# A change to a kernel

A Trainium2 kernel in raw Bass. Each change is traced through the code before it is run; then its result is given, and at the end why.

## The inputs

From the reference program:

~~~python
kernel_name = 'mk_dlrm_tower_d1_rec_r8_1a6e3d'
~~~

The reference program's inputs, by name, type and shape:

~~~text
r_dense_x: float32 [2048, 128]
ids: int32 [2048, 26]
tbl_0: float32 [1250, 128]
tbl_1: float32 [1250, 128]
tbl_2: float32 [1000, 128]
tbl_3: float32 [1000, 128]
tbl_4: float32 [1000, 128]
tbl_5: float32 [1000, 128]
tbl_6: float32 [1250, 128]
tbl_7: float32 [125000, 128]
tbl_8: float32 [12500, 128]
tbl_9: float32 [1000, 128]
tbl_10: float32 [1250, 128]
tbl_11: float32 [12500, 128]
tbl_12: float32 [1000, 128]
tbl_13: float32 [1250, 128]
tbl_14: float32 [12500, 128]
tbl_15: float32 [1250, 128]
tbl_16: float32 [12500, 128]
tbl_17: float32 [1000, 128]
tbl_18: float32 [12500, 128]
tbl_19: float32 [12500, 128]
tbl_20: float32 [12500, 128]
tbl_21: float32 [1000, 128]
tbl_22: float32 [1250, 128]
tbl_23: float32 [1250, 128]
tbl_24: float32 [1000, 128]
tbl_25: float32 [1000, 128]
W_top1: float32 [479, 512]
b_top1: float32 [512]
W_top2: float32 [512, 256]
b_top2: float32 [256]
W_top3: float32 [256, 1]
~~~

## The kernel

This version passes the check below.

~~~python
import concourse.bass as bass
from concourse import mybir
from contextlib import ExitStack
import math
def diagonals(features):
    wide = features - 1
    half = wide // 2
    short = (half - 1) // 3
    split = 2 * short + 1
    first = [1, short + 1, split + 1]
    rest = [(half + 1, 0, half), (split, 0, half), (split, half, half)]
    return [[(n * wide, first[c] + n, 0, wide) for n in range(short)] + [(short * wide, *rest[c])] for c in range(3)]
def pairs(features):
    out = []
    for chunk in diagonals(features):
        for _, d, first, rows in chunk:
            for i in range(first, first + rows):
                a, b = i, i + d
                if b >= features:
                    a, b = i + 1, b - features
                out.append((min(a, b), max(a, b)))
    return out
def dlrm_tower_kernel(nc, x_t, ids_g, ids_h, gathered, held, often, w1, b1, w2, b2, w3, out):
    fp32 = mybir.dt.float32
    f32r = mybir.dt.float32r
    i32 = mybir.dt.int32
    u32 = mybir.dt.uint32
    ALU = mybir.AluOpType
    ACT = mybir.ActivationFunctionType
    UC = x_t.shape[1]
    UNITS, NH = ids_h.shape[0], ids_h.shape[1] // UC - 1
    D = gathered[0].shape[1]
    B = UNITS * UC
    NG = len(gathered)
    F = NG + 1 + NH
    DENSE = F - 1
    EXTRA = NH
    TILE = 128
    UNIT = UC // TILE
    S = 4
    SIDES = 2
    PAIR = S // SIDES
    FP = -(-F // 4) * 4
    M = PAIR * FP
    SIDE = 128 // SIDES
    FR = F + 1
    ROWS_UP = SIDE * (SIDES - 1) + M
    BANK = 512
    GB = 8
    BATCHES = UC // S // GB
    HALF = BATCHES // UNIT
    GROUPS = UC // S
    PAIRS = F * (F - 1) // 2
    ZC = 3
    ZR = PAIRS // ZC
    CHUNKS = diagonals(F)
    H1, H2 = w1.shape[1], w2.shape[1]
    N1, N2 = H1 // 128, H2 // 128
    HR = held.shape[0]
    HC = held.shape[1] // (NH * D)
    EC = often.shape[1] // D
    PC = 4
    PIECES = HC // PC
    SLOTS = NH + 1
    PER_ROW = 2
    AHEAD = 2
    DIRECT = 2
    BANKS = [(f, min(4, NG - f)) for f in range(0, NG, 4)]
    NB = len(BANKS)
    RING = 3
    GRING = 2
    HOTS = 4
    OFTEN = EXTRA_UNITS
    assert UNIT == 2 and N1 == 4 and N2 == 2 and NH % PER_ROW == 0
    assert ZC * ZR == PAIRS and HR == 128 and PC * PIECES == HC and GB * M <= BANK and FR <= FP
    assert min(OFTEN, default=2) >= 1
    def is_last(j):
        return j == UNITS - 1
    def merged(*spans):
        at = [(start + (end - start) * (n + 0.5) / len(steps), m, n, step)
              for m, (steps, start, end) in enumerate(spans) for n, step in enumerate(steps)]
        return [step for *_, step in sorted(at)]
    HELD_BACK = [("l1", n) for n in range(N1)] + [("l2", n) for n in range(N2)]
    def tables_of(i):
        return list(range(NH)) + ([EXTRA] if i in OFTEN else [])
    def pieces_of(o):
        chunks = EC if o == EXTRA else HC
        return [(c, min(PC, chunks - c)) for c in range(0, chunks, PC)]
    def bank_count(i, w):
        first, count = BANKS[w]
        return count - 1 if i in OFTEN and first + count == NG else count
    def hot_steps(o):
        return [("hot", (o, q)) for q in range(len(pieces_of(o)))]
    def steps(i):
        later, last = i > 0, is_last(i)
        rows = [("rows", w) for w in range(UNIT * NB)]
        tables = tables_of(i)
        gram = [("gram", b) for b in range(BATCHES)]
        z = [("z", c) for c in range(ZC)] if later else []
        whole = later and not last
        l1 = [("l1", n) for n in range(N1)] if whole else []
        l2 = [("l2", n) for n in range(N2)] + [("weigh", 0)] if whole else []
        l3 = [("l3", 0)] if whole else []
        following = [("next hot", (o, q)) for o in range(2) for q in range(PIECES)]
        end = tables[-1]
        after = {o: [] for o in tables}
        for w in range(NB):
            after[2 * w] += [rows[w]]
        after[5] += [("dense", 0)]
        after[6] += z[:1]
        after[7] += z[1:]
        if i == 0:
            after[NH - 2] += [("weights", 0)]
        if whole:
            after[end - 1] += rows[NB:NB + 1] + l1[:1] + following[:1]
            after[end] += l1[1:2] + following[1:2] + rows[NB + 1:NB + 2] + l1[2:] + rows[NB + 2:NB + 3]
        else:
            after[end] += following[:2] + rows[NB:NB + 2 if last else NB + 3]
        found = []
        for o in tables:
            found += [("held", o)]
            if o + 2 <= end:
                found += hot_steps(o + 2)
            found += after[o]
        rest = following[2:]
        if whole:
            return found + gram[:HALF] + [("parts", 0)] + rows[-1:] + rest + l2 + gram[HALF:] + l3
        if last:
            return found + gram[:HALF] + [("parts", 0)] + rows[-2:] + gram[HALF:]
        found += gram[:HALF - 1] + rows[-1:] + rest + gram[HALF - 1:HALF]
        return found + [("weights low", 0), ("parts", 0)] + gram[HALF:]
    plan = [steps(i) for i in range(UNITS)]
    def closes_bank(o):
        return o % 2 == 1 or o == EXTRA
    ring_nth = {}
    copy_nth = {}
    hot_nth = {}
    for i in range(UNITS):
        for kind, k in plan[i]:
            if kind == "rows":
                ring_nth[i, kind, k] = len(ring_nth)
                copy_nth[i, kind, k] = len(copy_nth)
            elif kind == "dense":
                copy_nth[i, kind, k] = len(copy_nth)
            elif kind == "held":
                if k % 2 == 0:
                    ring_nth[i, kind, k // 2] = len(ring_nth)
                if closes_bank(k):
                    copy_nth[i, kind, k // 2] = len(copy_nth)
                for q in range(len(pieces_of(k))):
                    hot_nth[i, k, q] = len(hot_nth)
    ring_bank = {n: bank for bank, n in ring_nth.items()}
    def pieces_by(i):
        return sum(len(pieces_of(o)) for u in range(i) for o in tables_of(u))
    def last_piece(i, o):
        return hot_nth[i, o, len(pieces_of(o)) - 1]
    ctx = ExitStack()
    with ctx:
        placed_at = {}
        def sb(name, shape, dt):
            placed_at[name] = -(-nc.sbuf_base // 32) * 32
            return ctx.enter_context(nc.sbuf_tensor(name, shape, dt))
        def sem(name):
            return ctx.enter_context(nc.semaphore(name))
        gram = sb("gram", [ROWS_UP, PAIR, F, GROUPS], fp32)
        z_h = sb("z_h", [ZR + 1, ZC, UC], f32r)
        z_l = sb("z_l", [ZR + 1, ZC, UC], f32r)
        h1_h = sb("h1_h", [128, N1, UC], f32r)
        h1_x = sb("h1_x", [128, 2, UC], fp32)
        h2 = nc.alloc_sbuf_tensor_at("h2", [128, N2, UC], fp32, offset=placed_at["z_h"])
        y = nc.alloc_sbuf_tensor_at("y", [1, UC], fp32, offset=placed_at["h1_x"])
        def raw_and_low(name, shape, raw_shape=None, raw_name=None):
            low = sb(name, shape, f32r)
            return nc.alloc_sbuf_tensor_at(raw_name or name[:-1] + "raw", raw_shape or shape, fp32,
                                           offset=placed_at[name]), low
        idx = sb("idx", [128, B // TILE, NG], i32)
        emb = sb("emb", [128, UNIT, NG, D], fp32)
        z_raw, h1_l = raw_and_low("h1_l", [128, N1, UC], [ZR, ZC, UC], "z_raw")
        dense = sb("dense", [128, UC], fp32)
        ident = sb("ident", [128, 128], fp32)
        row_ids = sb("row_ids", [HR, HC + EC], i32)
        ids_row = sb("ids_row", [128, SLOTS, UC], i32)
        hot = sb("hot", [HR, HOTS, PC, UC], f32r)
        late = {}
        late_at = placed_at["hot"]
        for name, shape, dt in (("z_raw", [ZR, ZC, UC], fp32), ("z_h", [ZR + 1, ZC, UC], f32r), ("z_l", [ZR + 1, ZC, UC], f32r),
                                ("den_h", [128, S, GROUPS], f32r), ("den_l", [128, S, GROUPS], f32r),
                                ("weigh", [128, 2, UC], fp32), ("y", [1, UC], fp32)):
            late[name] = nc.alloc_sbuf_tensor_at("late_" + name, shape, dt, offset=late_at)
            late_at += 4 * math.prod(shape[1:])
        assert late_at <= placed_at["hot"] + 4 * HOTS * PC * UC
        held_h = sb("held_h", [HR, NH, HC, D], f32r)
        held_raw, held_l = raw_and_low("held_l", [HR, NH, HC, D])
        if OFTEN:
            often_h = sb("often_h", [HR, EC, D], f32r)
            often_raw, often_l = raw_and_low("often_l", [HR, EC, D])
        feat = sb("feat", [128, UC, FP], fp32)
        den_h = sb("den_h", [128, S, GROUPS], f32r)
        den_l = sb("den_l", [128, S, GROUPS], f32r)
        w1z_h = sb("w1z_h", [ZR + 1, ZC, H1], f32r)
        w1z_raw, w1z_l = raw_and_low("w1z_l", [ZR + 1, ZC, H1])
        w1d_h = sb("w1d_h", [128, H1], f32r)
        w1d_raw, w1d_l = raw_and_low("w1d_l", [128, H1])
        w2_h = sb("w2_h", [128, N1, H2], f32r)
        w2_raw, w2_l = raw_and_low("w2_l", [128, N1, H2])
        w3_sb = sb("w3_sb", [128, N2], fp32)
        ones = sb("ones", [128, 1], fp32)
        b2_sb = sb("b2_sb", [128, N2], fp32)
        z_rows = [ZR + (c == ZC - 1) for c in range(ZC)]
        weight_parts = [tuple(w[0:z_rows[c], c, :] for w in (w1z_raw, w1z_h, w1z_l)) for c in range(ZC)]
        weight_parts += [tuple(w[:] for w in (w1d_raw, w1d_h, w1d_l))]
        weight_parts += [tuple(w[:, c:c + 2, :] for w in (w2_raw, w2_h, w2_l)) for c in range(0, N1, 2)]
        NW = len(weight_parts)
        products_dram = nc.dram_tensor("products_dram", [2, S, FR, F, GROUPS], fp32)
        def ps(name, shape):
            return ctx.enter_context(nc.psum_tensor(name, shape, fp32))
        ps_feat = ps("ps_feat", [128, RING, BANK])
        ps_gram = ps("ps_gram", [128, GRING, BANK])
        ps_mix = ps("ps_mix", [128, 2, BANK])
        ps_rows = ps("ps_rows", [128, 1, BANK])
        ps_raw = [banks[0:HR, :, :].rearrange("p n d -> p (n d)") for banks in (ps_mix, ps_gram)]
        row_nums = ps_rows[0:HR, 0, 0:HC + EC].bitcast(i32)
        first_ids_in = sem("first_ids_in")
        other_ids_in = sem("other_ids_in")
        rows_in = [[sem(f"rows_in{h}_{w}") for w in range(NB)] for h in range(UNIT)]
        ids_row_in = [sem(f"ids_row_in{p}") for p in range(NH // PER_ROW + 1)]
        dense_in = sem("dense_in")
        held_in = [sem(f"held_in{o}") for o in range(NH)]
        weights_in = sem("weights_in")
        small_in = sem("small_in")
        cleared = sem("cleared")
        numbered = sem("numbered")
        rows_numbered = sem("rows_numbered")
        held_high = sem("held_high")
        held_split = sem("held_split")
        often_in = sem("often_in")
        often_high = sem("often_high")
        often_split = sem("often_split")
        raw_copied = sem("raw_copied")
        w_high = sem("w_high")
        w_split = sem("w_split")
        hot_made = sem("hot_made")
        hot_used = sem("hot_used")
        rows_full = sem("rows_full")
        held_full = sem("held_full")
        act_out = sem("act_out")
        gram_done = sem("gram_done")
        gram_act = sem("gram_act")
        gram_stored = sem("gram_stored")
        dense_high = sem("dense_high")
        dense_low = sem("dense_low")
        z_in = [sem(f"z_in{c}") for c in range(ZC)]
        z_high = sem("z_high")
        z_low = sem("z_low")
        l1_done = sem("l1_done")
        bias_row = sem("bias_row")
        h1_high = sem("h1_high")
        h1_low = sem("h1_low")
        l2_done = sem("l2_done")
        h2_made = sem("h2_made")
        h2_last = sem("h2_last")
        first_weighed = sem("first_weighed")
        weighed = sem("weighed")
        l3_done = sem("l3_done")
        y_made = sem("y_made")
        y_out = sem("y_out")
        block = ctx.enter_context(nc.Block())
        def reached(eng, s, value):
            if value > 0:
                eng.wait_ge(s, value)
        def copied_out(eng, i, *bank):
            eng.wait_ge(act_out, copy_nth[i, *bank] + 1)
        last_bank = {("l1", 0): (ps_feat, 0), ("l1", 1): (ps_feat, 1), ("l1", 2): (ps_feat, 2), ("l1", 3): (ps_gram, 0),
                     ("l2", 0): (ps_gram, 1), ("l2", 1): (ps_mix, 1), ("l3", 0): (ps_rows, 0)}
        mix = {("l1", 0): 0, ("l1", 1): 1, ("l1", 2): 0, ("l1", 3): 1, ("l2", 0): 0, ("l2", 1): 1, ("l3", 0): 0}
        def bank_of(j, kind, k):
            bank, slot = last_bank[kind, k] if is_last(j) else (ps_mix, mix[kind, k])
            return bank[:, slot, 0:UC]
        def products_out(eng, nth):
            reached(eng, gram_act, nth + 1)
        def products_copy(i, b):
            src = ps_gram[0:ROWS_UP, (i * BATCHES + b) % GRING, 0:GB * M].rearrange("p (g s f) -> p s f g", g=GB, f=FP)[:, :, 0:F, :]
            return gram[:, :, :, b * GB:(b + 1) * GB], src
        def slot_of(i, bank):
            return ring_nth[i, *bank] % RING
        def feature_bank(i, kind, k):
            if kind == "rows":
                h, first, n = k // NB, BANKS[k % NB][0], bank_count(i, k % NB)
                src = ps_feat[:, slot_of(i, (kind, k)), 0:n * TILE].rearrange("d (f b) -> d b f", f=n)
                return src, slice(first, first + n), slice(h * TILE, (h + 1) * TILE)
            if kind == "held" and 2 * k == EXTRA:
                return ps_feat[:, slot_of(i, (kind, k)), 0:UC].unsqueeze(2), slice(NG - 1, NG), slice(0, UC)
            if kind == "held":
                src = ps_feat[:, slot_of(i, (kind, k)), 0:2 * UC].rearrange("d (f b) -> d b f", f=2)
                return src, slice(NG + 2 * k, NG + 2 * k + 2), slice(0, UC)
            return dense[:].unsqueeze(2), slice(DENSE, DENSE + 1), slice(0, UC)
        def z_of(j):
            return (late["z_raw"], late["z_h"], late["z_l"]) if is_last(j) else (z_raw, z_h, z_l)
        def dense_of(j):
            return (late["den_h"], late["den_l"]) if is_last(j) else (den_h, den_l)
        def weigh_of(j):
            return late["weigh"] if j == UNITS - 2 else h1_x
        def y_of(j):
            return late["y"] if j == UNITS - 2 else y
        def dense_cols():
            return dense[:].rearrange("d (g s) -> d s g", s=S)
        def load_table(eng, o):
            eng.dma_start(held_raw[:, o, :, :], held[:, o * HC * D:(o + 1) * HC * D].rearrange("p (c d) -> p c d", c=HC)
                          ).then_inc(held_in[o], 16)
        def store_products(eng, i, which):
            for s in which:
                side, within = divmod(s, PAIR)
                row = side * SIDE + within * FP
                eng.dma_start(products_dram[i % 2, s, :, :, :], gram[row:row + FR, within, :, :]).then_inc(gram_stored, 16)
        def load_pairs(eng, i, which):
            for c, chunk in enumerate(CHUNKS):
                for p, d, row, rows in chunk[which]:
                    at = (i % 2) * S * FR * F * GROUPS + (row * (F + 1) + d) * GROUPS
                    eng.dma_start(z_of(i)[0][p:p + rows, c, :],
                                  bass.AP(products_dram, at, [[(F + 1) * GROUPS, rows], [FR * F * GROUPS, S], [1, GROUPS]])
                                  ).then_inc(z_in[c], 16)
        @block.sync
        def _(sp):
            def weights():
                for c in range(ZC):
                    sp.dma_start(w1z_raw[0:ZR, c, :], w1[c * ZR:(c + 1) * ZR, :]).then_inc(weights_in, 16)
                sp.dma_start(w1z_raw[ZR:ZR + 1, ZC - 1, :], b1[:, :]).then_inc(weights_in, 16)
                sp.dma_start(w1d_raw[:], w1[PAIRS:PAIRS + D, :]).then_inc(weights_in, 16)
                sp.dma_start(w2_raw[:], w2.rearrange("(c p) n -> p c n", p=128)).then_inc(weights_in, 16)
                sp.dma_start(w3_sb[:], w3[:, :]).then_inc(small_in, 16)
                sp.dma_start(b2_sb[:], b2[:, :]).then_inc(small_in, 16)
            def load_dense(i):
                reached(sp, dense_low, i)
                sp.dma_start(dense[:], x_t[i * D:(i + 1) * D, :]).then_inc(dense_in, 16)
            def load_ids_rows(i, p):
                first, end = p * PER_ROW, min((p + 1) * PER_ROW, SLOTS)
                users = [u for u in range(i) if end - 1 in tables_of(u)]
                if users:
                    sp.wait_ge(hot_made, last_piece(users[-1], end - 1) + 1)
                sp.dma_start(ids_row[:, first:end, :].rearrange("q o b -> q (o b)"),
                             ids_h[i:i + 1, first * UC:end * UC].to_broadcast([128, (end - first) * UC])
                             ).then_inc(ids_row_in[p], 16)
            def products_through_dram(i):
                sp.wait_ge(gram_act, (i + 1) * BATCHES)
                store_products(sp, i, range(S // 2) if is_last(i) else range(S))
                sp.wait_ge(gram_stored, (i + 1) * S * 16)
                if is_last(i):
                    sp.wait_ge(hot_used, len(hot_nth))
                else:
                    reached(sp, l2_done, i * N2)
                load_pairs(sp, i, slice(0, 3) if is_last(i) else slice(None))
            def store_y(j):
                sp.wait_ge(y_made, j + 1)
                sp.dma_start(out[:, j * UC:(j + 1) * UC], y_of(j)[:]).then_inc(y_out, 16)
            sp.dma_start(idx[:, 0:UNIT, :], ids_g[:, 0:UNIT, :]).then_inc(first_ids_in, 16)
            load_ids_rows(0, 0)
            sp.wait_ge(held_in[0], 16)
            for o in range(AHEAD, NH):
                if o % PER_ROW == 0:
                    load_ids_rows(0, o // PER_ROW)
                load_table(sp, o)
                if o == AHEAD:
                    sp.dma_start(idx[:, UNIT:, :], ids_g[:, UNIT:, :]).then_inc(other_ids_in, 16)
            load_dense(0)
            for i in range(UNITS):
                if i == 0:
                    weights()
                    if OFTEN:
                        sp.dma_start(often_raw[:], often.rearrange("p (c d) -> p c d", c=EC)).then_inc(often_in, 16)
                if not is_last(i):
                    for p in range(NH // PER_ROW):
                        load_ids_rows(i + 1, p)
                    if i + 1 in OFTEN:
                        load_ids_rows(i + 1, NH // PER_ROW)
                    load_dense(i + 1)
                if i > 0 and not is_last(i):
                    store_y(i - 1)
                products_through_dram(i)
            store_y(UNITS - 2)
            store_y(UNITS - 1)
            sp.wait_ge(y_out, 16 * UNITS)
        @block.gpsimd
        def _(pool):
            nc.gpsimd.iota(row_ids[:, 0:HC], pattern=[[1, HC]], base=0, channel_multiplier=HC).then_inc(numbered, 1)
            nc.gpsimd.iota(row_ids[:, HC:], pattern=[[1, EC]], base=0, channel_multiplier=EC).then_inc(numbered, 1)
            pool.wait_ge(cleared, 1)
            nc.gpsimd.affine_select(out=ident[:], in_=ident[:], compare_op=ALU.not_equal, fill=1.0, base=0,
                                    pattern=[[-1, 128]], channel_multiplier=1).then_inc(numbered, 1)
            def gather(i):
                for h in range(UNIT):
                    for w, (first, _) in enumerate(BANKS):
                        count = bank_count(i, w)
                        reached(pool, rows_full, (i - 1) * UNIT * NB + h * NB + w + 1)
                        for f in range(first, first + count):
                            table = gathered[f]
                            pool.indirect_dma_start(
                                emb[:, h, f, :], None, table,
                                bass.IndirectOffsetOnAxis(
                                    ap=idx[:, i * UNIT + h, f:f + 1].bitcast(u32), axis=0),
                            ).then_inc(rows_in[h][w], 16)
            pool.wait_ge(first_ids_in, 16)
            gather(0)
            pool.wait_ge(other_ids_in, 16)
            for i in range(1, UNITS):
                gather(i)
        @block.tensor
        def _(pe):
            def bank_free(i, bank):
                nth = ring_nth[i, *bank] - RING
                if nth >= 0:
                    copied_out(pe, *ring_bank[nth])
            def rows(i, k):
                h, w = k // NB, k % NB
                first, count = BANKS[w][0], bank_count(i, w)
                bank_free(i, ("rows", k))
                pe.wait_ge(rows_in[h][w], 16 * sum(bank_count(u, w) for u in range(i + 1)))
                for f in range(count):
                    ins = nc.tensor.transpose(ps_feat[:, slot_of(i, ("rows", k)), f * TILE:(f + 1) * TILE],
                                              emb[:, h, first + f, :], ident[:])
                ins.then_inc(rows_full, 1)
            def table(i, o):
                if o % 2 == 0:
                    bank_free(i, ("held", o // 2))
                if o == EXTRA:
                    if i == min(OFTEN):
                        pe.wait_ge(often_split, 1)
                    high, low = often_h, often_l
                else:
                    if i == 0:
                        pe.wait_ge(held_split, o + 1)
                    high, low = held_h[:, o, :, :], held_l[:, o, :, :]
                dst = ps_feat[:, slot_of(i, ("held", o // 2)), (o % 2) * UC:(o % 2 + 1) * UC]
                pieces = pieces_of(o)
                for q, (first, count) in enumerate(pieces):
                    n = hot_nth[i, o, q]
                    pe.wait_ge(hot_made, n + 1)
                    for c in range(count):
                        moving = hot[:, n % HOTS, c, :]
                        ends = q == len(pieces) - 1 and c == count - 1
                        nc.tensor.matmul(dst, high[:, first + c, :], moving, start=q == 0 and c == 0, stop=False)
                        ins = nc.tensor.matmul(dst, low[:, first + c, :], moving, start=False, stop=ends)
                    ins.then_inc(hot_used, 1)
            def products(i, b):
                if b % HALF == 0:
                    if i == 0:
                        pe.wait_ge(held_split, NH)
                    h = b // HALF
                    pe.wait_ge(act_out, max(n for (u, kind, k), n in copy_nth.items()
                                            if u == i and (kind != "rows" or k // NB <= h)) + 1)
                nth = i * BATCHES + b
                products_out(pe, nth - GRING)
                for g in range(GB):
                    for side in range(SIDES):
                        b0 = (b * GB + g) * S + side * PAIR
                        two = feat[:, b0:b0 + PAIR, :].rearrange("d s f -> d (s f)")
                        ins = nc.tensor.matmul(ps_gram[side * SIDE:side * SIDE + M, nth % GRING, g * M:(g + 1) * M],
                                               two, two, start=True, stop=True)
                ins.then_inc(gram_done, 1)
            def three(w_high, w_low, v_high, v_low):
                return [(w_high, v_high), (w_high, v_low), (w_low, v_high)]
            def l2_terms(k, c):
                n = slice(k * 128, (k + 1) * 128)
                return three(w2_h[:, c, n], w2_l[:, c, n], h1_h[:, c, :], h1_l[:, c, :])
            def l1_chunk(j, k, c):
                n = slice(k * 128, (k + 1) * 128)
                if c == 0:
                    terms = three(w1d_h[:, n], w1d_l[:, n], *(part[:, :, :] for part in dense_of(j)))
                else:
                    rows = slice(0, z_rows[c - 1])
                    terms = three(w1z_h[rows, c - 1, n], w1z_l[rows, c - 1, n],
                                  *(part[rows, c - 1, :] for part in z_of(j)[1:]))
                for m, term in enumerate(terms):
                    ins = nc.tensor.matmul(bank_of(j, "l1", k), *term, start=c == 0 and m == 0,
                                           stop=c == ZC and m == 2)
                if c == ZC:
                    ins.then_inc(l1_done, 1)
            def mix_free(j, kind, k):
                if kind == "l1" and k == 0:
                    reached(pe, y_made, j)
                elif kind == "l1" and k == 1:
                    reached(pe, h2_made, j * N2)
                elif kind == "l1":
                    pe.wait_ge(h1_low, j * N1 + k - 1)
                elif kind == "l2":
                    pe.wait_ge(h1_low, j * N1 + 3 + k)
                else:
                    pe.wait_ge(h2_made, j * N2 + 1)
            def later(j, kind, k):
                if not is_last(j):
                    mix_free(j, kind, k)
                if kind == "l1":
                    if k == 0:
                        pe.wait_ge(dense_low, j + 1)
                        pe.wait_ge(w_split, NW)
                        pe.wait_ge(bias_row, 2)
                    for c in range(ZC + 1):
                        if k == 0 and c > 0:
                            pe.wait_ge(z_low, j * ZC + c)
                        l1_chunk(j, k, c)
                elif kind == "l2":
                    for c in range(N1 - 1):
                        if k == 0:
                            pe.wait_ge(h1_low, j * N1 + c + 1)
                        for m, term in enumerate(l2_terms(k, c)):
                            nc.tensor.matmul(bank_of(j, "l2", k), *term, start=c == 0 and m == 0, stop=False)
                    if k == N2 - 1:
                        pe.wait_ge(h1_low, (j + 1) * N1)
                        for other in range(N2):
                            for m, term in enumerate(l2_terms(other, N1 - 1)):
                                ins = nc.tensor.matmul(bank_of(j, "l2", other), *term, start=False, stop=m == 2)
                            ins.then_inc(l2_done, 1)
                elif kind == "l3" and is_last(j):
                    o = bank_of(j, kind, k)
                    for c in range(N2):
                        if c == 0:
                            pe.wait_ge(h2_made, j * N2 + 1)
                        else:
                            pe.wait_ge(h2_last, 1)
                        ins = nc.tensor.matmul(o[0:1, :], w3_sb[:, c:c + 1], h2[:, c, :], start=c == 0, stop=c == N2 - 1)
                    ins.then_inc(l3_done, 1)
                elif kind == "l3":
                    pe.wait_ge(weighed, j + 1)
                    nc.tensor.matmul(bank_of(j, kind, k)[0:1, :], ones[:], weigh_of(j)[:, 1, :], start=True, stop=True
                                     ).then_inc(l3_done, 1)
            def unit(i):
                for kind, k in plan[i]:
                    if kind == "rows":
                        rows(i, k)
                    elif kind == "held":
                        table(i, k)
                    elif kind == "gram":
                        products(i, k)
                    elif kind in ("l1", "l2", "l3"):
                        later(i - 1, kind, k)
            pe.wait_ge(numbered, 3)
            pe.wait_ge(cleared, 4)
            unit(0)
            pe.wait_ge(small_in, 32)
            for i in range(1, UNITS):
                unit(i)
            j = UNITS - 1
            for kind, k in HELD_BACK:
                later(j - 1, kind, k)
            products_out(pe, (j + 1) * BATCHES - 1)
            products_out(pe, (j + 1) * BATCHES - 2)
            pe.wait_ge(dense_low, j + 1)
            for n in range(N1):
                l1_chunk(j, n, 0)
            for c in range(ZC):
                pe.wait_ge(z_low, j * ZC + c + 1)
                for n in range(N1):
                    l1_chunk(j, n, c + 1)
            later(j - 1, "l3", 0)
            pe.wait_ge(h2_made, j * N2)
            for n in range(N2):
                later(j, "l2", n)
            later(j, "l3", 0)
        @block.scalar
        def _(act):
            def table_raw(o):
                if o - 2 >= DIRECT:
                    act.wait_ge(held_split, o - 1)
                act.wait_ge(held_in[o], 16)
                nc.scalar.copy(ps_raw[o % 2], held_raw[:, o, :, :].rearrange("p c d -> p (c d)")).then_inc(raw_copied, 1)
            def table_high(o):
                act.wait_ge(held_in[o], 16)
                nc.scalar.copy(held_h[:, o, :, :], held_raw[:, o, :, :]).then_inc(held_high, 1)
            def weights_high(n):
                if n == 0:
                    act.wait_ge(weights_in, 16 * (ZC + 3))
                raw, high, _ = weight_parts[n]
                nc.scalar.copy(high, raw).then_inc(w_high, 1)
            def features(i, kind, k):
                if kind == "dense":
                    act.wait_ge(dense_in, 16 * (i + 1))
                    reached(act, gram_done, i * BATCHES)
                elif kind == "rows":
                    act.wait_ge(rows_full, i * UNIT * NB + k + 1)
                else:
                    act.wait_ge(hot_used, last_piece(i, min(2 * k + 1, EXTRA)) + 1)
                src, f, b = feature_bank(i, kind, k)
                nc.scalar.copy(feat[:, b, f], src).then_inc(act_out, 1)
            def bias_ones(j):
                nc.scalar.copy(z_of(j)[1][96:ZR + 1, ZC - 1, :], ones[96:ZR + 1, :].to_broadcast([ZR + 1 - 96, UC])
                               ).then_inc(bias_row, 1)
            def dense_part(i):
                if is_last(i):
                    act.wait_ge(hot_used, len(hot_nth))
                else:
                    reached(act, l1_done, i * N1)
                nc.scalar.copy(dense_of(i)[0][:], dense_cols()).then_inc(dense_high, 1)
                if is_last(i):
                    bias_ones(i)
            def products(i, b):
                if b < 2:
                    reached(act, gram_stored, i * S * 16)
                act.wait_ge(gram_done, i * BATCHES + b + 1)
                nc.scalar.copy(*products_copy(i, b)).then_inc(gram_act, 1)
            def later(j, kind, k):
                if kind == "z":
                    act.wait_ge(z_in[k], 16 * len(CHUNKS[k]) * (j + 1))
                    if not is_last(j):
                        reached(act, l1_done, j * N1)
                        reached(act, weighed, j)
                    raw, high, _ = z_of(j)
                    nc.scalar.copy(high[0:ZR, k, :], raw[:, k, :]).then_inc(z_high, 1)
                elif kind == "l1":
                    act.wait_ge(l1_done, j * N1 + k + 1)
                    nc.scalar.activation(h1_h[:, k, :], bank_of(j, kind, k), ACT.Relu).then_inc(h1_high, 1)
                elif kind == "l2" and k == N2 - 1:
                    for n in range(1 if is_last(j) else N2):
                        act.wait_ge(l2_done, j * N2 + n + 1)
                        nc.scalar.activation(h2[:, n, :], bank_of(j, "l2", n), ACT.Relu,
                                             bias=b2_sb[:, n:n + 1]).then_inc(h2_made, 1)
            def unit(i):
                for kind, k in plan[i]:
                    if kind in ("rows", "dense"):
                        features(i, kind, k)
                    elif kind == "held" and closes_bank(k):
                        features(i, kind, k // 2)
                    elif kind == "gram":
                        products(i, k)
                    elif kind == "weights":
                        for n in range(NW):
                            weights_high(n)
                        if OFTEN:
                            act.wait_ge(often_in, 16)
                            nc.scalar.copy(often_h[:], often_raw[:]).then_inc(often_high, 1)
                    elif kind == "parts":
                        dense_part(i)
                    elif kind in ("z", "l1", "l2"):
                        later(i - 1, kind, k)
                    elif kind == "hot" and k[1] == 0 and i == 0 and k[0] + 1 < NH:
                        table_high(k[0] + 1)
                        table_raw(k[0] + 1)
            for o in range(AHEAD):
                load_table(act, o)
            act.wait_ge(cleared, 3)
            nc.scalar.copy(h1_x[:, 1, 0:1], ones[:])
            bias_ones(0)
            for o in range(3):
                table_high(o)
                if o >= DIRECT:
                    table_raw(o)
            unit(0)
            act.wait_ge(small_in, 32)
            for i in range(1, UNITS):
                unit(i)
            act.wait_ge(gram_act, UNITS * BATCHES)
            store_products(act, UNITS - 1, range(S // 2, S))
            for kind, k in HELD_BACK:
                if kind == "l1":
                    later(UNITS - 2, kind, k)
            act.wait_ge(gram_stored, UNITS * S * 16)
            load_pairs(act, UNITS - 1, slice(3, None))
            later(UNITS - 2, "l2", N2 - 1)
            for c in range(ZC):
                later(UNITS - 1, "z", c)
            for n in range(N1):
                later(UNITS - 1, "l1", n)
            later(UNITS - 1, "l2", N2 - 1)
        @block.vector
        def _(dve):
            nc.vector.memset(ident[:], 0.0).then_inc(cleared, 1)
            nc.vector.memset(ones[:], 1.0).then_inc(cleared, 1)
            nc.vector.memset(ps_gram[:], 0.0).then_inc(cleared, 1)
            nc.vector.memset(feat[:, :, F:FP], 0.0).then_inc(cleared, 1)
            def table_low(o):
                dve.wait_ge(held_high, o + 1)
                if o < DIRECT:
                    nc.vector.tensor_tensor(held_l[:, o, :, :], held_raw[:, o, :, :], held_h[:, o, :, :].bitcast(fp32),
                                            ALU.subtract).then_inc(held_split, 1)
                else:
                    dve.wait_ge(raw_copied, o - DIRECT + 1)
                    nc.vector.tensor_tensor(held_l[:, o, :, :].rearrange("p c d -> p (c d)"), ps_raw[o % 2],
                                            held_h[:, o, :, :].rearrange("p c d -> p (c d)").bitcast(fp32),
                                            ALU.subtract).then_inc(held_split, 1)
            def weights_low(n):
                dve.wait_ge(w_high, n + 1)
                raw, high, low = weight_parts[n]
                nc.vector.tensor_tensor(low, raw, high.bitcast(fp32), ALU.subtract).then_inc(w_split, 1)
            def one_hot(i, o, q):
                n = hot_nth[i, o, q]
                first, count = pieces_of(o)[q]
                if q == 0:
                    p = o // PER_ROW
                    loads = sum(end in tables_of(u) for u in range(i + 1) for end in [min(p * PER_ROW + 1, EXTRA)])
                    dve.wait_ge(ids_row_in[p], 16 * loads)
                reached(dve, hot_used, n - HOTS + 1)
                number = (HC if o == EXTRA else 0) + first
                nc.vector.tensor_tensor(hot[:, n % HOTS, 0:count, :],
                                        bass.AP(ids_row, o * UC, [[SLOTS * UC, HR], [0, count], [1, UC]]),
                                        row_nums[:, number:number + count].unsqueeze(2).to_broadcast([HR, count, UC]),
                                        ALU.is_equal).then_inc(hot_made, 1)
            def dense_part(i):
                dve.wait_ge(dense_high, i + 1)
                if i == 0 or is_last(i):
                    bias_zeros(i)
                high, low = dense_of(i)
                nc.vector.tensor_tensor(low[:], dense_cols(), high[:].bitcast(fp32), ALU.subtract
                                        ).then_inc(dense_low, 1)
            def bias_zeros(j):
                dve.wait_ge(bias_row, 3 if is_last(j) else 1)
                nc.vector.tensor_tensor(z_of(j)[2][96:ZR + 1, ZC - 1, :], ones[96:ZR + 1, :].to_broadcast([ZR + 1 - 96, UC]),
                                        z_of(j)[1][96:ZR + 1, ZC - 1, :].bitcast(fp32), ALU.subtract).then_inc(bias_row, 1)
            def weigh(j):
                dve.wait_ge(h2_made, (j + 1) * N2)
                to = weigh_of(j)
                if j < UNITS - 2:
                    reached(dve, y_out, 16 * j)
                nc.vector.tensor_scalar(to[:, 0, :], h2[:, 0, :], w3_sb[:, 0:1], None, ALU.mult
                                        ).then_inc(first_weighed, 1)
                dve.wait_ge(first_weighed, j + 1)
                nc.vector.scalar_tensor_tensor(to[:, 1, :], h2[:, 1, :], w3_sb[:, 1:2], to[:, 0, :],
                                               ALU.mult, ALU.add).then_inc(weighed, 1)
            def later(j, kind, k):
                if kind == "z":
                    dve.wait_ge(z_high, j * ZC + k + 1)
                    raw, high, low = z_of(j)
                    nc.vector.tensor_tensor(low[0:ZR, k, :], raw[:, k, :], high[0:ZR, k, :].bitcast(fp32),
                                            ALU.subtract).then_inc(z_low, 1)
                elif kind == "l1":
                    dve.wait_ge(h1_high, j * N1 + k + 1)
                    nc.vector.scalar_tensor_tensor(h1_l[:, k, :], bank_of(j, kind, k), 0.0, h1_h[:, k, :].bitcast(fp32),
                                                   ALU.max, ALU.subtract).then_inc(h1_low, 1)
                elif kind == "l2":
                    dve.wait_ge(l2_done, j * N2 + k + 1)
                    nc.vector.tensor_scalar(h2[:, k, :], bank_of(j, kind, k), b2_sb[:, k:k + 1], 0.0, ALU.add, ALU.max
                                            ).then_inc(h2_last, 1)
                elif kind == "weigh":
                    dve.wait_ge(h1_low, (j + 1) * N1)
                    weigh(j)
                elif kind == "l3":
                    dve.wait_ge(l3_done, j + 1)
                    if j == UNITS - 2:
                        dve.wait_ge(y_out, 16 * (UNITS - 2))
                    nc.vector.tensor_copy(y_of(j)[:].rearrange("o (g s) -> o s g", s=S),
                                          bank_of(j, kind, k)[0:1, :].rearrange("o (s g) -> o s g", s=S)).then_inc(y_made, 1)
            def unit(i):
                for kind, k in plan[i]:
                    if kind == "hot":
                        if i == 0 and k[1] == 0:
                            table_low(k[0])
                        one_hot(i, *k)
                    elif kind == "next hot":
                        if not is_last(i):
                            one_hot(i + 1, *k)
                    elif kind == "weights low":
                        if OFTEN:
                            dve.wait_ge(often_high, 1)
                            nc.vector.tensor_tensor(often_l[:], often_raw[:], often_h[:].bitcast(fp32), ALU.subtract
                                                    ).then_inc(often_split, 1)
                        for n in range(NW):
                            weights_low(n)
                    elif kind == "parts":
                        dense_part(i)
                    elif kind in ("z", "l1", "weigh", "l3"):
                        later(i - 1, kind, k)
            dve.wait_ge(numbered, 2)
            nc.vector.tensor_copy(row_nums, row_ids[:]).then_inc(rows_numbered, 1)
            dve.wait_ge(rows_numbered, 1)
            for o in range(2):
                for q in range(PIECES):
                    one_hot(0, o, q)
                table_low(o)
            unit(0)
            dve.wait_ge(small_in, 32)
            for i in range(1, UNITS):
                unit(i)
            for kind, k in HELD_BACK:
                if kind == "l1":
                    later(UNITS - 2, kind, k)
            for c in range(ZC):
                later(UNITS - 1, "z", c)
            later(UNITS - 2, "weigh", 0)
            for n in range(N1):
                later(UNITS - 1, "l1", n)
            later(UNITS - 1, "l2", N2 - 1)
            later(UNITS - 2, "l3", 0)
            later(UNITS - 1, "l3", 0)
SAMPLES = 256
HELD = 10
EXTRA_UNITS = (1, 3, 5, 7)
def kernel(**inputs):
    import numpy as _np
    import concourse.bacc as _bacc
    from concourse import mybir as _mybir
    from concourse.bass_utils import run_bass_kernel_spmd as _run
    lay = {name: _np.asarray(a) for name, a in inputs.items()}
    nt = lay["ids"].shape[1]
    fewest = min(lay[f"tbl_{t}"].shape[0] for t in range(nt))
    held = [t for t in range(nt) if lay[f"tbl_{t}"].shape[0] == fewest][:HELD]
    gathered = [t for t in range(nt) if t not in held]
    often = gathered[-1]
    place = gathered + held + [nt]
    row = {}
    for a in range(nt + 1):
        for b in range(a + 1, nt + 1):
            row[a, b] = len(row)
    order = [row[tuple(sorted((place[a], place[b])))] for a, b in pairs(nt + 1)]
    order += list(range(len(row), lay["W_top1"].shape[0]))
    assert sorted(order) == list(range(lay["W_top1"].shape[0]))
    lay["W_top1"] = lay["W_top1"][order]
    lay["ids_h"] = lay["ids"][:, held + [often]].reshape(-1, SAMPLES, HELD + 1).transpose(0, 2, 1).reshape(-1, (HELD + 1) * SAMPLES)
    short = -fewest % 128
    lay["often"] = _np.pad(lay[f"tbl_{often}"], ((0, -lay[f"tbl_{often}"].shape[0] % 128), (0, 0))).reshape(128, -1)
    lay["held"] = _np.concatenate([_np.pad(lay.pop(f"tbl_{t}"), ((0, short), (0, 0))).reshape(128, -1) for t in held], 1)
    lay["ids"] = lay["ids"][:, gathered].reshape(-1, 128, len(gathered)).transpose(1, 0, 2)
    dim = lay["r_dense_x"].shape[1]
    lay["dense_t"] = lay.pop("r_dense_x").reshape(-1, SAMPLES, dim).transpose(0, 2, 1).reshape(-1, SAMPLES)
    for name in ("b_top2", "W_top3"):
        lay[name] = lay[name].reshape(-1, 128).T
    lay["b_top1"] = lay["b_top1"].reshape(1, -1)
    nc = _bacc.Bacc("TRN2", target_bir_lowering=False, num_devices=1, dynamic_dma_scratch_size=4096)
    arrays, ap = {}, {}
    for name, a in lay.items():
        a = _np.ascontiguousarray(a)
        arrays[f"in_{name}"] = a
        ap[name] = nc.dram_tensor(f"in_{name}", a.shape, _mybir.dt.from_np(a.dtype), kind="ExternalInput").ap()
    rows = lay["ids_h"].shape[0] * SAMPLES
    out = nc.dram_tensor("out_y", (1, rows), _mybir.dt.float32, kind="ExternalOutput").ap()
    dlrm_tower_kernel(nc, ap["dense_t"], ap["ids"], ap["ids_h"], [ap[f"tbl_{t}"] for t in gathered],
                      ap["held"], ap["often"], ap["W_top1"], ap["b_top1"], ap["W_top2"],
                      ap["b_top2"], ap["W_top3"], out)
    r = _run(nc, [arrays], core_ids=[0])
    return r.results[0]["out_y"].reshape(rows, 1)
~~~

## The check

Each version is built for the chip and then run in the instruction-level simulator with its race detector on. The run must end, and the outputs must be finite and agree with the reference within bounds. A version can fail by a data race, a semaphore race, a deadlock, NaN or inf, wrong values, a read of memory that it has not written, or a refusal by the build. The simulator fills memory that was never written with NaN and refuses most reads of bytes that still belong to an earlier tile. The race detector takes semaphore waits and drains, with what follows from them, as order. Queue order serves between TensorE's matmuls and transposes, except in the row-tile case below; on another engine it does not order a compute instruction's write after an earlier compute instruction's read, whatever the distance. It also counts as data races, when nothing orders them, two engines on one PSUM bank and 32-partition quadrant, reads included; two matmuls from different row tiles of one tiling mode into one bank and quadrant; and two Pool instructions in which different Q7 cores both read or both write the same 16 partitions, the cores being counted from each operand's start partition. A wait on an engine's compute instruction covers its earlier compute instructions. Most reads of SBUF or PSUM bytes last written under another tensor's name are refused, padding included.

## Change 1, to the kernel above

~~~diff
--- before.py
+++ after.py
@@ -71,9 +71,10 @@
     GRING = 2
     HOTS = 4
     OFTEN = EXTRA_UNITS
+    WHOLE = 5
     assert UNIT == 2 and N1 == 4 and N2 == 2 and NH % PER_ROW == 0
     assert ZC * ZR == PAIRS and HR == 128 and PC * PIECES == HC and GB * M <= BANK and FR <= FP
-    assert min(OFTEN, default=2) >= 1
+    assert 0 in OFTEN and len(OFTEN) > 1
     def is_last(j):
         return j == UNITS - 1
     def merged(*spans):
@@ -116,12 +117,16 @@
             after[end] += l1[1:2] + following[1:2] + rows[NB + 1:NB + 2] + l1[2:] + rows[NB + 2:NB + 3]
         else:
             after[end] += following[:2] + rows[NB:NB + 2 if last else NB + 3]
-        found = []
+        found = [("split", o) for o in SPLITS[:2]] if i == 0 else []
         for o in tables:
+            if i == 0 and o + 2 < len(SPLITS):
+                found += [("split", SPLITS[o + 2])]
             found += [("held", o)]
             if o + 2 <= end:
                 found += hot_steps(o + 2)
             found += after[o]
+        if i == 0:
+            found += [("low", o) for o in range(WHOLE)]
         rest = following[2:]
         if whole:
             return found + gram[:HALF] + [("parts", 0)] + rows[-1:] + rest + l2 + gram[HALF:] + l3
@@ -129,6 +134,8 @@
             return found + gram[:HALF] + [("parts", 0)] + rows[-2:] + gram[HALF:]
         found += gram[:HALF - 1] + rows[-1:] + rest + gram[HALF - 1:HALF]
         return found + [("weights low", 0), ("parts", 0)] + gram[HALF:]
+    SPLITS = list(range(WHOLE, NH)) + list(range(WHOLE))
+    high_nth = {o: n for n, o in enumerate(SPLITS)}
     plan = [steps(i) for i in range(UNITS)]
     def closes_bank(o):
         return o % 2 == 1 or o == EXTRA
@@ -361,12 +368,12 @@
                 load_table(sp, o)
                 if o == AHEAD:
                     sp.dma_start(idx[:, UNIT:, :], ids_g[:, UNIT:, :]).then_inc(other_ids_in, 16)
+            sp.dma_start(often_raw[:], often.rearrange("p (c d) -> p c d", c=EC)).then_inc(often_in, 16)
+            load_ids_rows(0, NH // PER_ROW)
             load_dense(0)
             for i in range(UNITS):
                 if i == 0:
                     weights()
-                    if OFTEN:
-                        sp.dma_start(often_raw[:], often.rearrange("p (c d) -> p c d", c=EC)).then_inc(often_in, 16)
                 if not is_last(i):
                     for p in range(NH // PER_ROW):
                         load_ids_rows(i + 1, p)
@@ -421,14 +428,19 @@
             def table(i, o):
                 if o % 2 == 0:
                     bank_free(i, ("held", o // 2))
+                raw = i == 0 and (o < WHOLE or o == EXTRA)
+                if raw:
+                    pe.wait_ge(often_in if o == EXTRA else held_in[o], 16)
+                elif i == 0:
+                    pe.wait_ge(held_split, o - WHOLE + 1)
+                elif i == 1 and o < WHOLE:
+                    pe.wait_ge(held_split, NH - WHOLE + o + 1)
+                elif o == EXTRA and i == OFTEN[1]:
+                    pe.wait_ge(often_split, 1)
                 if o == EXTRA:
-                    if i == min(OFTEN):
-                        pe.wait_ge(often_split, 1)
-                    high, low = often_h, often_l
+                    high, low, whole = often_h, often_l, often_raw
                 else:
-                    if i == 0:
-                        pe.wait_ge(held_split, o + 1)
-                    high, low = held_h[:, o, :, :], held_l[:, o, :, :]
+                    high, low, whole = (part[:, o, :, :] for part in (held_h, held_l, held_raw))
                 dst = ps_feat[:, slot_of(i, ("held", o // 2)), (o % 2) * UC:(o % 2 + 1) * UC]
                 pieces = pieces_of(o)
                 for q, (first, count) in enumerate(pieces):
@@ -437,13 +449,17 @@
                     for c in range(count):
                         moving = hot[:, n % HOTS, c, :]
                         ends = q == len(pieces) - 1 and c == count - 1
+                        if raw:
+                            ins = nc.tensor.matmul(dst, whole[:, first + c, :], moving.bitcast(fp32),
+                                                   start=q == 0 and c == 0, stop=ends)
+                            continue
                         nc.tensor.matmul(dst, high[:, first + c, :], moving, start=q == 0 and c == 0, stop=False)
                         ins = nc.tensor.matmul(dst, low[:, first + c, :], moving, start=False, stop=ends)
                     ins.then_inc(hot_used, 1)
             def products(i, b):
                 if b % HALF == 0:
                     if i == 0:
-                        pe.wait_ge(held_split, NH)
+                        pe.wait_ge(held_split, NH - WHOLE)
                     h = b // HALF
                     pe.wait_ge(act_out, max(n for (u, kind, k), n in copy_nth.items()
                                             if u == i and (kind != "rows" or k // NB <= h)) + 1)
@@ -558,8 +574,8 @@
         @block.scalar
         def _(act):
             def table_raw(o):
-                if o - 2 >= DIRECT:
-                    act.wait_ge(held_split, o - 1)
+                if o - 2 >= WHOLE:
+                    act.wait_ge(held_split, o - 1 - WHOLE)
                 act.wait_ge(held_in[o], 16)
                 nc.scalar.copy(ps_raw[o % 2], held_raw[:, o, :, :].rearrange("p c d -> p (c d)")).then_inc(raw_copied, 1)
             def table_high(o):
@@ -630,18 +646,15 @@
                         dense_part(i)
                     elif kind in ("z", "l1", "l2"):
                         later(i - 1, kind, k)
-                    elif kind == "hot" and k[1] == 0 and i == 0 and k[0] + 1 < NH:
-                        table_high(k[0] + 1)
-                        table_raw(k[0] + 1)
+                    elif kind == "split":
+                        table_high(k)
+                        if k >= WHOLE:
+                            table_raw(k)
             for o in range(AHEAD):
                 load_table(act, o)
             act.wait_ge(cleared, 3)
             nc.scalar.copy(h1_x[:, 1, 0:1], ones[:])
             bias_ones(0)
-            for o in range(3):
-                table_high(o)
-                if o >= DIRECT:
-                    table_raw(o)
             unit(0)
             act.wait_ge(small_in, 32)
             for i in range(1, UNITS):
@@ -666,12 +679,13 @@
             nc.vector.memset(ps_gram[:], 0.0).then_inc(cleared, 1)
             nc.vector.memset(feat[:, :, F:FP], 0.0).then_inc(cleared, 1)
             def table_low(o):
-                dve.wait_ge(held_high, o + 1)
-                if o < DIRECT:
+                dve.wait_ge(held_high, high_nth[o] + 1)
+                if o < WHOLE:
+                    dve.wait_ge(hot_used, hot_nth[0, o, PIECES - 1] + 1)
                     nc.vector.tensor_tensor(held_l[:, o, :, :], held_raw[:, o, :, :], held_h[:, o, :, :].bitcast(fp32),
                                             ALU.subtract).then_inc(held_split, 1)
                 else:
-                    dve.wait_ge(raw_copied, o - DIRECT + 1)
+                    dve.wait_ge(raw_copied, o - WHOLE + 1)
                     nc.vector.tensor_tensor(held_l[:, o, :, :].rearrange("p c d -> p (c d)"), ps_raw[o % 2],
                                             held_h[:, o, :, :].rearrange("p c d -> p (c d)").bitcast(fp32),
                                             ALU.subtract).then_inc(held_split, 1)
@@ -739,15 +753,18 @@
             def unit(i):
                 for kind, k in plan[i]:
                     if kind == "hot":
-                        if i == 0 and k[1] == 0:
+                        if i == 0 and k[1] == 0 and WHOLE <= k[0] < NH:
                             table_low(k[0])
                         one_hot(i, *k)
+                    elif kind == "low":
+                        table_low(k)
                     elif kind == "next hot":
                         if not is_last(i):
                             one_hot(i + 1, *k)
                     elif kind == "weights low":
                         if OFTEN:
                             dve.wait_ge(often_high, 1)
+                            dve.wait_ge(hot_used, last_piece(0, EXTRA) + 1)
                             nc.vector.tensor_tensor(often_l[:], often_raw[:], often_h[:].bitcast(fp32), ALU.subtract
                                                     ).then_inc(often_split, 1)
                         for n in range(NW):
@@ -762,7 +779,6 @@
             for o in range(2):
                 for q in range(PIECES):
                     one_hot(0, o, q)
-                table_low(o)
             unit(0)
             dve.wait_ge(small_in, 32)
             for i in range(1, UNITS):
@@ -780,7 +796,7 @@
             later(UNITS - 1, "l3", 0)
 SAMPLES = 256
 HELD = 10
-EXTRA_UNITS = (1, 3, 5, 7)
+EXTRA_UNITS = (0, 1, 3, 5, 7)
 def kernel(**inputs):
     import numpy as _np
     import concourse.bacc as _bacc
~~~

### Trace

1. The diff in order.
- Constants: adds `WHOLE = 5` and requires `0 in OFTEN`.
- `steps(0)`: adds "split" steps (two first, then one before each `("held", o)`) and "low" steps after the tables.
- `SPLITS` = 5,6,7,8,9,0,1,2,3,4, with `high_nth` as its inverse.
- sync: `often_raw` and id row slot 10 are loaded earlier, on `often_in` and `ids_row_in[5]`.
- tensor `table`: in unit 0, tables 0 to 4 and EXTRA use one fp32 matmul on `held_raw`/`often_raw`. The waits on `held_split` are renumbered.
- tensor `products`: waits for `held_split` 5.
- scalar: `table_raw` waits for `held_split >= o - 1 - WHOLE`. The conversions move from "hot" steps to "split" steps, and the three before `unit(0)` go.
- vector: `table_low` waits on `high_nth`, on `hot_used` for o < 5, and on `raw_copied` for the rest. It is called at "hot" for 5 to 9 and at "low" for 0 to 4. `often_l` gains a `hot_used` wait.
- `EXTRA_UNITS` gains 0.

2. Sizes. `ps_raw` holds 2 x 512 = 1024 words per partition and is filled with HC*D words. D = 128 (`w1d_raw` has 128 partitions filled by D rows), so HC = 8, PC = 4 and PIECES = 2. EXTRA = 10. The bias rows `96:ZR + 1` need ZR >= 96, so PAIRS >= 288, F >= 25, NG >= 14 and NB >= 4. `("rows", 1)` therefore exists in unit 0.

3. Names and scope. `steps` reads `SPLITS` when it is called, and `plan` is built after `SPLITS` is assigned. No NameError follows.

4. The fp32 matmul. The operands are `whole[:, first + c, :]` in fp32 and `moving.bitcast(fp32)`, both SBUF, with 256 output columns in half a bank. The one-hot is 0 or 1, so the product picks the whole table row. `held_raw` is written by DMA under that name and guarded by `pe.wait_ge(held_in[o], 16)`, which closes the first-read question.

5. Does the in-place `held_l` write overtake the tensor reads of `held_raw`? `dve.wait_ge(hot_used, hot_nth[0, o, PIECES - 1] + 1)` covers the last piece of o, and `held_high` covers the scalar read. For `often_l` the pair is `often_high` and `last_piece(0, EXTRA) + 1`. Both close.

6. Unit 0 plan, first part, with the steps each engine acts on:
split 5, split 6, split 7, held 0, hot 2, rows 0, split 8, held 1, hot 3, split 9, held 2, hot 4, rows 1, split 0, held 3, hot 5, split 1, held 4, hot 6, ...
Ring numbers: held bank 0 -> 0, rows 0 -> 1, held bank 1 -> 2, rows 1 -> 3. Copy numbers: rows 0 -> 0, held bank 0 (at held 1) -> 1. Hot numbers: table o takes 2o and 2o + 1.

7. Scalar from the start. Splits 5 and 6: `o - 2 >= WHOLE` is false, so it copies table 5 to `ps_gram` and table 6 to `ps_mix`; `raw_copied` = 2, `held_high` = 2. Split 7: `act.wait_ge(held_split, 7 - 1 - 5)` asks for 1. Who raises it? `table_low(5)`, called on vector at `("hot", (5, 0))`.

8. Can vector reach that? Pieces 0 to 3 are made before `unit(0)`. Tables 2, 3 and 4 are pieces 4 to 9, and piece 9 waits for `hot_used >= 6`. Tensor runs table 0 (used 2), rows 0 (ring 1, no earlier owner), table 1 (used 4) and table 2 (ring 2, no earlier owner, used 6). None of these needs a scalar copy. Vector makes piece 9, enters `table_low(5)`, finds `held_high >= 1` and `raw_copied >= 1`, and sets `held_split` = 1. The wait at split 7 closes.

9. Scalar continues. It copies table 7, then does rows 0 (`act_out` = 1). Next comes split 8, ahead of held 1: `act.wait_ge(held_split, 8 - 1 - 5)` asks for 2. The second increment is `table_low(6)`, called only at `("hot", (6, 0))`, since "low" steps come after all tables and the calls before `unit(0)` were removed.

10. Vector after `table_low(5)` executes `one_hot(0, 5, 0)`: n = 10, `reached(dve, hot_used, n - HOTS + 1)` asks for 7. Piece 6 is the first piece of table 3, so `hot_used` = 7 needs tensor to have run table 3.

11. Tensor after table 2 (used 6) is at rows 1, ahead of table 3. `bank_free(0, ("rows", 1))` gives nth = 3 - 3 = 0, whose owner is held bank 0. `copied_out` waits for `act_out >= copy_nth + 1 = 2`. That increment is scalar's feature copy at held 1, behind split 8 on scalar.

12. The cycle: scalar at split 8 needs `held_split` 2; vector at piece 10 needs `hot_used` 7; tensor at rows 1 needs `act_out` 2; that comes from scalar's own held 1, behind split 8. Values stand at `held_split` 1, `hot_used` 6, `act_out` 1. Could another incrementer break it? `held_split` rises only in `table_low`, `hot_used` only in `table`, `act_out` only in `features`; each is on a queue already blocked. Nothing breaks the loop.

13. Was the order harmless before? There the raw copy of table 8 came at hot (7, 0), after the held 1 copy. The move ahead of held 1 is what ties scalar to vector progress five tables on. DMA timing does not matter, as every edge is a fixed program position.

14. Remaining places, briefly. Gather counts use `bank_count(u, w)` on both pool and tensor sides, so the missing table in unit 0 agrees. The `ids_row_in[5]` load count for unit 0 is 1, with one load issued. The `ps_gram` use by odd raw copies is covered by `held_split >= 5` in `products`, which comes long after the stop.

15. Weighing. No race or illegal operand was found ahead of the stop, and the loop in step 12 is met on every schedule in the first unit. The forecast is that the run never ends: a deadlock among scalar, vector and tensor.

Verdict before the run: it deadlocks (chance of passing: 3 in 100).

### Result

The version deadlocked.

~~~text
DeadlockException: Deadlock detected!
simulate(): machine quiescent with 7 timeline(s) still parked — deadlock:
  Core 0: PE waits for ACT, ACT waits for DVE, DVE waits for PE.
  Core 0: PE is stuck at I-1217 (EventSemaphore, just before kernel.py:425): act_out (Sem144) is 1 and must be >= 2. ACT I-4971 (TensorCopy, kernel.py:598) would add 1, but comes 2 instructions after I-4968, where ACT is stuck; 115 more instructions would add to it.
  Core 0: ACT is stuck at I-4968 (EventSemaphore, just before kernel.py:580): held_split (Sem133) is 1 and must be >= 2. DVE I-5620 (TensorTensor, kernel.py:689) would add 1, but comes 3 instructions after I-5615, where DVE is stuck; 8 more instructions would add to it.
  Core 0: DVE is stuck at I-5615 (TensorTensor, kernel.py:705): hot_used (Sem141) is 6 and must be >= 7. PE I-1227 (Matmult, kernel.py:453) would add 1, but comes 9 instructions after I-1217, where PE is stuck; 168 more instructions would add to it.
  Core 0: PL is stuck at I-485 (RegisterMove, just before kernel.py:403): rows_full (Sem142) is 1 and must be >= 2. PE I-1221 (Matmult, kernel.py:425) would add 1, but comes 4 instructions after I-1217, where PE is stuck; 62 more instructions would add to it.
  Core 0: SP is stuck at I-99 (DMACopy, kernel.py:347): hot_made (Sem140) is 10 and must be >= 12. DVE I-5615 (TensorTensor, kernel.py:705) would add 1, but DVE is stuck at it; 164 more instructions would add to it.
~~~

## Trying a fix

Step 12 holds: ACT's held_split (1, needs 2), DVE's hot_used (6, needs 7) and PE's act_out (1, needs 2) are its three edges. The repair tried here puts the held 1 feature copy ahead of split 8: each later split moves just behind its held step.

~~~diff
--- before.py
+++ after.py
@@ -120,7 +120,7 @@
         found = [("split", o) for o in SPLITS[:2]] if i == 0 else []
         for o in tables:
+            found += [("held", o)]
             if i == 0 and o + 2 < len(SPLITS):
                 found += [("split", SPLITS[o + 2])]
-            found += [("held", o)]
             if o + 2 <= end:
                 found += hot_steps(o + 2)
~~~

Held 1 raises act_out to 2 before split 8, so PE passes rows 1 and runs table 3, and DVE reaches table_low(6). Split 9 needs held_split 3, hence table 4 done, whose ring 4 bank needs only the rows 0 copy. SPLITS order and semaphore counts stay the same. The remaining risk is a fault later in unit 0 that the early stop hid, such as in the fp32 matmuls or the EXTRA table; the recount finds none. Chance of passing: 85 in 100.

The patched version passed the check.

The run confirms that the loop is gone and that no fault hid behind it in the checked run; it was not made on a chip. The patch cures the fault: ACT now makes the feature copy before the wait. Only splits 8, 0, 2 and 4 change place on ACT, since it does nothing at the even held steps before EXTRA. Given up is their head start on those copies; the rest of the change stays. No other printed place needs mending.

## Why change 1 failed

The deciding rule comes from the code and the message: a queue stopped at a wait cannot reach the increment behind it. Before the change, each raw copy that waited for `held_split` stood at a hot step behind the feature copies that PE needed, so ACT had already released the banks when it waited for DVE. The raw copy of table 2 came before `unit(0)`, but it had no such wait.

A chip would hang too; the Trainium skill, in "Debugging Trainium Hangs", lists unsatisfiable semaphore waits as a cause.

The trace in hindsight. The forecast was right. Steps 9 to 12 decided it, and they hold; the message's `hot_made` 10 agrees with pieces 0 to 9 having been made. Step 8 rightly let the first split wait through. Step 1 overstates one point, since `o + 2 < len(SPLITS)` puts a split before held 0 to held 7 only, not before each held step. The failing run settles the loop only. The overwrites closed in step 5 and the wait in `products` that covers the `ps_gram` use in step 14 lie after its stop; the patched version keeps those lines, and the check accepted them there.

To carry over. When a step with a wait moves earlier on one in-order queue, list the increments now behind it. Then follow the awaited engine back through its own waits, and through the buffer-reuse waits of the engines it needs, to see whether one of them needs such an increment.
